# A change to a kernel

A Trainium2 kernel in Tile for eight cores. Each change is traced through the code before it is run; then its result is given, and at the end why.

## The inputs

From the reference program:

~~~python
kernel_name = 'mk_early_fusion_d1_tok_img768_r4_a8b857'
~~~

The reference program's inputs, by name, type and shape, before any split over the cores:

~~~text
x: bfloat16 [32, 224, 224, 3]
txt: bfloat16 [32, 77, 192]
L0_tok_W: bfloat16 [3840, 192]
L0_tok_b: bfloat16 [192]
L0_attn_ln_w: bfloat16 [192]
L0_attn_w_comp: bfloat16 [192, 128]
L0_attn_w_qkv: bfloat16 [128, 576]
L0_attn_w_reso: bfloat16 [128, 48]
L0_attn_qn_w: bfloat16 [16]
L0_attn_kn_w: bfloat16 [16]
L0_attn_w_outgate: bfloat16 [128, 192]
L0_attn_head_decay: bfloat16 [12]
L0_attn_temperature: bfloat16 [1]
L0_attn_w_proj: bfloat16 [192, 192]
L0_attn_memn_w: bfloat16 [192]
L0_attn_ffn_ln_w: bfloat16 [192]
L0_attn_w1: bfloat16 [192, 512]
L0_attn_w2: bfloat16 [192, 512]
L0_attn_w3: bfloat16 [512, 192]
L0_ffn_router_w: bfloat16 [8, 192]
L0_ffn_w1: bfloat16 [8, 192, 768]
L0_ffn_b1: bfloat16 [8, 768]
L0_ffn_w2: bfloat16 [8, 768, 192]
L0_ffn_b2: bfloat16 [8, 192]
~~~

## The kernel

This version passes the check below.

~~~python
from contextlib import ExitStack, nullcontext
import numpy as np
import concourse.bass as bass
import concourse.tile as tile
from concourse import mybir
F32 = mybir.dt.float32
F16 = mybir.dt.float16
BF16 = mybir.dt.bfloat16
I32 = mybir.dt.int32
ALU = mybir.AluOpType
ACT = mybir.ActivationFunctionType
AX = mybir.AxisListType
ENG = mybir.EngineType
CORES = ("core_a", "core_b", "hbm")
BLOCKS = ((0, 1), (2, 3), (4, 5), (6, 7), (8,))
NB = len(BLOCKS)
ATTN_AT, ATTN_LEN = (0, 12, 35, 60, 85), (50, 60, 60, 60, 55)
MOE_AT, MOE_LEN = {0: 50, 1: 75, 4: 150}, {0: 30, 1: 30, 4: 12}
SPARSE = ((2, 3),)
SPARSE_AT, SPARSE_LEN = (122,), (33,)
NS = 4
NSLOT = (2 * 128 * NS - 8) // 128 + 8
ROW = 256
NCOL = 1152
def input_shard_spec():
    return {
        "x": (CORES, None, None, None),
        "txt": (CORES, None, None),
    }
def _constants():
    p = np.arange(128)
    ident = np.eye(128)
    causal = (p[:, None] <= p[None, :]).astype(np.float64)
    block = causal * ((p[:, None] // 32) == (p[None, :] // 32))
    km = np.zeros((128, 4, 17))
    km[p, p // 32, :] = (p % 32 < 16)[:, None]
    c16 = np.concatenate([ident, causal, block, km.reshape(128, -1)], axis=1).astype(np.float16)
    pos = np.stack([p, 128 + p, 256 + p % 32], 1)
    inv = 1.0 / 10000.0 ** (np.arange(0, 16, 2) / 16.0)
    fr = pos[:, :, None] * inv[None, None, :]
    cos = np.concatenate([np.cos(fr), np.cos(fr)], -1)
    sin = np.concatenate([-np.sin(fr), np.sin(fr)], -1)
    misc = -np.stack([(p % 16 < 8), (p % 16 >= 8)], 1).astype(np.float64)
    c32 = np.concatenate(
        [cos.reshape(128, -1), sin.reshape(128, -1), pos + 1.0, misc, np.tile(8.0 ** np.arange(7), (128, 1))], axis=1
    ).astype(np.float32)
    return c16, c32
def kernel(tc: tile.TileContext, ins: dict, outs: list) -> None:
    nc = tc.nc
    out = outs[0]
    V, A, G, PE = nc.vector, nc.scalar, nc.gpsimd, nc.tensor
    c16_np, c32_np = _constants()
    c16_d = nc.inline_tensor(c16_np, name="c16_tab")
    c32_d = nc.inline_tensor(c32_np, name="c32_tab")
    def bc(ap, axis, n):
        ap = ap.unsqueeze(axis)
        shape = list(ap.shape)
        shape[axis] = n
        return ap.to_broadcast(shape)
    with (
        tc.sbuf_pool(name="const", bufs=1) as cp,
        tc.sbuf_pool(name="big", bufs=1) as bp,
        tc.tile_pool(name="dram", bufs=1, space=bass.MemoryType.DRAM) as dp_,
        tc.psum_pool(name="psa", bufs=3) as pa_pool,
        tc.psum_pool(name="psb", bufs=2) as pb_pool,
        tc.psum_pool(name="psd", bufs=1) as pd_pool,
        tc.psum_pool(name="psw", bufs=2) as pw_pool,
    ):
        def ps(dtype=F32, b=1):
            pool = pb_pool if b % 2 else pa_pool
            return pool.tile([128, 512 if dtype == F32 else 1024], dtype, name="ps_t", tag="ps")
        def psd():
            return pd_pool.tile([128, 512], F32, name="pd_t", tag="pd")
        def ps2():
            return pw_pool.tile([128, 512], F32, name="pw_t", tag="pw")
        stack = ExitStack()
        patch = ExitStack()
        xp_ = patch.enter_context(tc.sbuf_pool(name="patch", bufs=1))
        xs = xp_.tile([56, 2, 14, 384], BF16, name="xs")
        xv = ins["x"].rearrange("i (y t p) (g x) c -> (i y) t p g (x c)", y=14, t=2, g=14)
        xsv = xs[:].rearrange("q t g (p f) -> q t p g f", p=8)
        wraw = xp_.tile([128, 2, 15, 192], BF16, name="wraw")
        wv = ins["L0_tok_W"].rearrange("(t p k) d -> p t k d", t=2, p=128)
        txs = cp.tile([77, 4, 192], BF16, name="txs")
        c16 = cp.tile([128, c16_np.shape[1]], F16, name="c16")
        c32 = cp.tile([128, c32_np.shape[1]], F32, name="c32")
        wcb = cp.tile([96, 2, 128], BF16, name="wcb")
        wall = cp.tile([128, 816], BF16, name="wall")
        wpb = cp.tile([96, 2, 192], BF16, name="wpb")
        wfb = cp.tile([96, 2, 1024], BF16, name="wfb")
        w3b = cp.tile([128, 4, 192], BF16, name="w3b")
        rwb = cp.tile([8, 192], BF16, name="rwb")
        b2b = cp.tile([8, 192], BF16, name="b2b")
        m1a = bp.tile([128, 8, 768], BF16, name="m1a")
        m1b = bp.tile([128, 8, 768], BF16, name="m1b")
        m2 = bp.tile([128, 8, 6, 192], BF16, name="m2")
        nc.sync.dma_start(c16[:], c16_d[:])
        nc.scalar.dma_start(c32[:], c32_d[:])
        for p in range(8):
            (nc.sync, nc.scalar)[p % 2].dma_start(xsv[:, 0, p], xv[:, 0, p])
        nc.scalar.dma_start(wraw[:, 0], wv[:, 0])
        nc.scalar.dma_start(wraw[:, 1], wv[:, 1])
        for p in range(8):
            nc.sync.dma_start(xsv[:, 1, p], xv[:, 1, p])
        nc.sync.dma_start(txs[:], ins["txt"].rearrange("i t d -> t i d"))
        nc.sync.dma_start(wcb[:], ins["L0_attn_w_comp"].rearrange("(m p) n -> p m n", p=96))
        nc.sync.dma_start(wall[:, 0:576], ins["L0_attn_w_qkv"][:])
        nc.sync.dma_start(wall[:, 576:768], ins["L0_attn_w_outgate"][:])
        nc.sync.dma_start(wall[:, 768:816], ins["L0_attn_w_reso"][:])
        nc.sync.dma_start(wpb[:], ins["L0_attn_w_proj"].rearrange("(m p) n -> p m n", p=96))
        nc.sync.dma_start(wfb[:, :, 0:512], ins["L0_attn_w1"].rearrange("(m p) n -> p m n", p=96))
        nc.sync.dma_start(wfb[:, :, 512:1024], ins["L0_attn_w2"].rearrange("(m p) n -> p m n", p=96))
        nc.sync.dma_start(rwb[:], ins["L0_ffn_router_w"][:])
        nc.sync.dma_start(b2b[:], ins["L0_ffn_b2"][:])
        nc.sync.dma_start(w3b[:], ins["L0_attn_w3"].rearrange("(m p) n -> p m n", p=128))
        G.tensor_copy(m1a[0:1, 0, 0:1], xs[0:1, 1, 0, 336:337])
        G.tensor_copy(m1b[0:1, 0, 0:1], xs[0:1, 1, 0, 336:337])
        G.tensor_copy(m2[0:1, 0, 0, 0:1], xs[0:1, 1, 0, 336:337])
        V.memset(m1b[64:128].rearrange("p e f -> p (e f)").bitcast(F32), 0.0)
        nc.sync.dma_start(m1b[64:65], ins["L0_ffn_b1"][:].unsqueeze(0))
        nc.sync.dma_start(m1a[:], ins["L0_ffn_w1"][:, 0:128].rearrange("e p f -> p e f"))
        nc.sync.dma_start(m1b[0:64], ins["L0_ffn_w1"][:, 128:192].rearrange("e p f -> p e f"))
        for e in range(0, 8, 2):
            nc.sync.dma_start(m2[:, e:e + 2], ins["L0_ffn_w2"][e:e + 2].rearrange("e (j p) d -> p e j d", p=128))
        id16 = c16[:, 0:128]
        causal = c16[:, 128:256]
        blockm = c16[:, 256:384]
        kvm = c16[:, 384:384 + 68]
        cosv = c32[:, 0:48].rearrange("p (s d) -> p s d", s=3)
        sinv = c32[:, 48:96].rearrange("p (s d) -> p s d", s=3)
        posv = c32[:, 96:99]
        pow8 = c32[0:1, 101:108]
        nL, nR = (c32[:, 99 + j:100 + j] for j in range(2))
        def vec2(name, src):
            t = cp.tile([96, 2], BF16, name=name + "_b")
            nc.gpsimd.dma_start(t[:], src.rearrange("(m p) -> p m", p=96), allow_slow_non_contiguous=True)
            f = cp.tile([96, 2], F32, name=name)
            G.tensor_copy(f[:], t[:])
            return f
        tokb = vec2("tokb", ins["L0_tok_b"])
        lnw = vec2("lnw", ins["L0_attn_ln_w"])
        memw = vec2("memw", ins["L0_attn_memn_w"])
        ffw = vec2("ffw", ins["L0_attn_ffn_ln_w"])
        def bvec(name, src, n):
            t = cp.tile([128, n], BF16, name=name + "_b")
            nc.gpsimd.dma_start(t[:], src.partition_broadcast(128))
            f = cp.tile([128, n], F32, name=name)
            G.tensor_copy(f[:], t[:])
            return f
        qw = bvec("qw", ins["L0_attn_qn_w"][:], 16)
        kw = bvec("kw", ins["L0_attn_kn_w"][:], 16)
        hdec = bvec("hdec", ins["L0_attn_head_decay"][:], 12)
        temp = bvec("temp", ins["L0_attn_temperature"][:], 1)
        idb = cp.tile([128, 128], BF16, name="idb")
        V.tensor_copy(idb[:], id16)
        dummy = psd()
        def warm(rhs, n):
            with tc.high_priority(offset=-100000):
                for _ in range(n):
                    PE.matmul(dummy[:, 0:rhs.shape[-1]], lhsT=id16, rhs=rhs, start=True, stop=True)
        warm(c16[:, 0:452], 22)
        def rsqrt(y, x, n):
            xi = x.bitcast(I32)
            t = wk.tile([128, 72], I32, name="rs_t", tag="rs_t")
            y0 = wk.tile([128, 72], I32, name="rs_y", tag="rs_y")
            u = wk.tile([128, 72], F32, name="rs_u", tag="rs_u")
            V.tensor_scalar(t[:, :n], xi, 1, None, ALU.logical_shift_right)
            V.tensor_scalar(y0[:, :n], t[:, :n], -1.0, float(0x5F3759DF), ALU.mult, ALU.add)
            cur = y0[:, :n].bitcast(F32)
            for it in range(2):
                V.scalar_tensor_tensor(u[:, :n], cur, -0.5, x, ALU.mult, ALU.mult)
                V.tensor_tensor(u[:, :n], u[:, :n], cur, ALU.mult)
                nxt = y if it == 1 else cur
                V.scalar_tensor_tensor(nxt, u[:, :n], 1.5, cur, ALU.add, ALU.mult)
                cur = nxt
        w5 = wraw[:].rearrange("p t (k c) d -> p t k c d", k=5)
        fw, wL, wR, wG, cL, cR = (
            xp_.tile([128, 2, 3, 192], F16, name="w_" + n) for n in ("in", "l", "r", "g", "cl", "cr"))
        for t in range(2):
            W0, W1, W2, W3, W4 = (w5[:, t, k] for k in range(5))
            WP, WQ = (W1, W3) if t == 0 else (W2, W4)
            s12, s34, hp_ = (
                xp_.tile([128, 3, 192], F16, name="s%d" % n, tag="s%d" % n, bufs=2) for n in range(3))
            with tc.high_priority(offset=1000):
                G.tensor_tensor(hp_[:], W0, WP, ALU.add)
                G.tensor_tensor(wG[:, t], hp_[:], WQ, ALU.add)
            V.tensor_tensor(s12[:], W1, W2, ALU.add)
            V.tensor_tensor(s34[:], W3, W4, ALU.add)
            V.tensor_tensor(fw[:, t], W0, s12[:], ALU.add)
            V.tensor_tensor(fw[:, t], fw[:, t], s34[:], ALU.add)
            V.scalar_tensor_tensor(wL[:, t], s34[:], nL, fw[:, t], ALU.mult, ALU.add)
            V.scalar_tensor_tensor(wR[:, t], s12[:], nR, fw[:, t], ALU.mult, ALU.add)
            V.scalar_tensor_tensor(cL[:, t], WQ, nL, wG[:, t], ALU.mult, ALU.add)
            V.scalar_tensor_tensor(cR[:, t], WP, nR, wG[:, t], ALU.mult, ALU.add)
        xT = xp_.tile([128, 6, 14, 56], BF16, name="xT")
        for t in range(2):
            xg = xs[:, t].rearrange("q g (f c) -> q g c f", c=3)
            for c in range(3):
                pt = pw_pool.tile([128, 1024], BF16, name="pt", tag="pw")
                for g in range(14):
                    PE.transpose(pt[:, g * 56:(g + 1) * 56], xg[:, g, c], idb[0:56, 0:56])
                src = pt[:, 0:784].rearrange("p (g q) -> p g q", g=14)
                A.copy(xT[:, 3 * t + c], src)
                warm(xT[:, 3 * t + c].rearrange("p g q -> p (g q)")[:, 0:256], 6)
        hT = bp.tile([96, 2, NCOL], F16, name="hT")
        V.memset(hT[:, :, 1024:1152], 0.0)
        acc = {}
        for m in range(2):
            for hf in range(2):
                acc[m, hf] = ps(b=(2 * m + hf) // 3)
        started = set()
        def tmm(m, hf, oap, lhsT, rhs, last=False):
            st = (m, hf) not in started
            started.add((m, hf))
            PE.matmul(oap, lhsT=lhsT, rhs=rhs, start=st, stop=last, skip_group_check=True)
        for ck in range(6):
            t, c = divmod(ck, 3)
            gs = slice(1, 14) if t == 0 else slice(0, 13)
            ge = 0 if t == 0 else 13
            xv4 = xT[:, ck].rearrange("p g (i y) -> p g i y", y=14)
            last = ck == 5
            for m in range(2):
                ms = slice(96 * m, 96 * m + 96)
                a0_, a1_ = (acc[m, hf][0:96, 0:392].rearrange("p (g i y) -> p g i y", g=7, i=4) for hf in range(2))
                tmm(m, 0, a0_[:, 1:7, :, gs], fw[:, t, c, ms], xv4[:, 1:7, :, gs])
                tmm(m, 1, a1_[:, 0:6, :, gs], fw[:, t, c, ms], xv4[:, 7:13, :, gs])
                tmm(m, 0, a0_[:, 0, :, gs], wL[:, t, c, ms], xv4[:, 0, :, gs])
                tmm(m, 1, a1_[:, 6, :, gs], wR[:, t, c, ms], xv4[:, 13, :, gs])
                tmm(m, 0, a0_[:, 1:7, :, ge], wG[:, t, c, ms], xv4[:, 1:7, :, ge])
                tmm(m, 1, a1_[:, 0:6, :, ge], wG[:, t, c, ms], xv4[:, 7:13, :, ge])
                tmm(m, 0, a0_[:, 0, :, ge], cL[:, t, c, ms], xv4[:, 0, :, ge], last)
                tmm(m, 1, a1_[:, 6, :, ge], cR[:, t, c, ms], xv4[:, 13, :, ge], last)
        for m in range(2):
            hv = hT[:, m, 0:1024].rearrange("p (i t) -> p i t", i=4)[:, :, 0:196].rearrange(
                "p i (y g) -> p g i y", y=14)
            for hf in range(2):
                av = acc[m, hf][0:96, 0:392].rearrange("p (g i y) -> p g i y", g=7, i=4)
                ho = hv[:, 7 * hf:7 * hf + 7]
                if m == 0:
                    V.tensor_scalar(ho, av, tokb[:, m:m + 1], None, ALU.add)
                else:
                    A.activation(ho, av, ACT.Identity, bias=tokb[:, m:m + 1])
        tp = ps(BF16)
        tpv = tp[0:96, 0:640].rearrange("p (m i t) -> p m i t", m=2, i=4)
        for m in range(2):
            for i in range(4):
                PE.transpose(tpv[:, m, i, 0:77], txs[:, i, 96 * m:96 * m + 96], idb[0:77, 0:77])
        for m in range(2):
            A.copy(hT[:, m, 0:1024].rearrange("p (i t) -> p i t", i=4)[:, :, 196:256], tpv[:, m, :, 0:60])
            A.copy(hT[:, m, 1024:1152].rearrange("p (i t) -> p i t", i=4)[:, :, 0:17], tpv[:, m, :, 60:77])
        patch.close()
        wk = stack.enter_context(tc.sbuf_pool(name="work", bufs=2, reuse_waits="tile"))
        wqk = cp.tile([128, 384], BF16, name="wqk")
        G.tensor_copy(wqk[:].rearrange("p (s d h) -> p s h d", s=2, d=16),
                      wall[:, 0:384].rearrange("p (s h d) -> p s h d", s=2, h=12))
        wl = cp.tile([96, 2, 128], F16, name="wl")
        for m in range(2):
            V.tensor_scalar(wl[:, m], wcb[:, m], lnw[:, m:m + 1], 0.5, ALU.mult, ALU.mult)
        ones = cp.tile([96, 96], F16, name="ones")
        V.memset(ones[:], 1.0)
        pm = ps()
        for m in range(2):
            PE.matmul(pm[0:96, 0:128], lhsT=ones[:], rhs=wl[:, m], start=m == 0, stop=m == 1)
        wcc = cp.tile([96, 2, 128], F16, name="wcc")
        for m in range(2):
            V.scalar_tensor_tensor(wcc[:, m], pm[0:96, 0:128], -1.0 / 192.0, wl[:, m], ALU.mult, ALU.add)
        wp = cp.tile([96, 2, 192], F16, name="wp")
        wf = cp.tile([96, 2, 1024], F16, name="wf")
        for m in range(2):
            V.tensor_scalar(wp[:, m], wpb[:, m], memw[:, m:m + 1], 0.5, ALU.mult, ALU.mult)
            V.tensor_scalar(wf[:, m], wfb[:, m], ffw[:, m:m + 1], None, ALU.mult)
        rp = ps(BF16)
        PE.transpose(rp[:, 0:8], rwb[:, 0:128], idb[0:8, 0:8])
        PE.transpose(rp[0:64, 8:16], rwb[:, 128:192], idb[0:8, 0:8])
        rT = cp.tile([128, 2, 8], BF16, name="rT")
        V.tensor_copy(rT[:, 0], rp[:, 0:8])
        V.tensor_copy(rT[0:64, 1], rp[0:64, 8:16])
        ctab = cp.tile([128, 3, 2, 16, 12], F16, name="ctab")
        stab = cp.tile([128, 3, 2, 16, 12], F16, name="stab")
        for j, w in enumerate((qw, kw)):
            cw = cp.tile([128, 3, 16], F16, name="cw%d" % j)
            sw = cp.tile([128, 3, 16], F16, name="sw%d" % j)
            G.tensor_tensor(cw[:], cosv, bc(w[:], 1, 3), ALU.mult)
            G.tensor_tensor(sw[:, :, 0:8], sinv[:, :, 0:8], bc(w[:, 8:16], 1, 3), ALU.mult)
            G.tensor_tensor(sw[:, :, 8:16], sinv[:, :, 8:16], bc(w[:, 0:8], 1, 3), ALU.mult)
            G.tensor_copy(ctab[:, :, j], bc(cw[:], 3, 12))
            G.tensor_copy(stab[:, :, j], bc(sw[:], 3, 12))
        dk = cp.tile([128, 12], F32, name="dk")
        A.activation(dk[:], hdec[:], ACT.Tanh, scale=0.5)
        V.tensor_scalar(dk[:], dk[:], 0.325, 0.625, ALU.mult, ALU.add)
        V.tensor_scalar(dk[:], dk[:], 1e-5, 0.999, ALU.max, ALU.min)
        dtt = cp.tile([128, 12], F32, name="dtt")
        V.tensor_scalar(dtt[:], dk[:], -1.0, 1.0, ALU.mult, ALU.add)
        lnd = cp.tile([128, 12], F32, name="lnd")
        A.activation(lnd[:], dk[:], ACT.Ln)
        dtab = cp.tile([128, 3, 24], F32, name="dtab")
        for j in range(3):
            A.activation(dtab[:, j, 0:12], lnd[:], ACT.Exp, scale=posv[:, j:j + 1])
        dtmp = cp.tile([128, 3, 12], F32, name="dtmp")
        V.tensor_scalar(dtmp[:], dtab[:, :, 0:12], 1e-8, None, ALU.add)
        V.reciprocal(dtmp[:], dtmp[:])
        V.tensor_tensor(dtab[:, :, 12:24], dtmp[:], bc(dtt[:], 1, 3), ALU.mult)
        dtb = cp.tile([128, 3, 24], BF16, name="dtb")
        V.tensor_copy(dtb[:], dtab[:])
        yTa = bp.tile([128, NCOL], F16, name="yTa")
        yTb = bp.tile([128, NCOL], F16, name="yTb")
        with tc.high_priority(offset=-1000):
            G.memset(yTb[64:128, :], 0.0)
            G.memset(yTb[64:65, :], 1.0)
        kv = bp.tile([128, 4, 2, 3, 68], BF16, name="kv")
        accs = bp.tile([128, 9, 192], F32, name="accs")
        wes = bp.tile([128, 9, 8], F32, name="wes")
        qd = bp.tile([128, 9, 24, 32], BF16, name="qd")
        vg = bp.tile([128, 9, 12, 17], F16, name="vg")
        with tc.high_priority(offset=-1000):
            G.memset(qd[:, :, :, 16:32], 0.0)
            G.memset(vg[:, :, :, 16:17], 1.0)
        res = bp.tile([128, 9, 192], BF16, name="res")
        rowset = []
        for g in range(len(SPARSE)):
            rowset.append((
                bp.tile([128, NS, ROW], F16, name="yr%d" % g),
                dp_.tile([NS * 128, ROW], F16, name="ybuf%d" % g),
                dp_.tile([NSLOT * 128, 192], BF16, name="obuf%d" % g),
                cp.tile([128, NS, 2, 8], F32, name="hot%d" % g),
                cp.tile([128, NS, 8], F32, name="rank%d" % g),
                cp.tile([128, NS, 2], F32, name="wk2%d" % g),
                cp.tile([128, NS + 1, 8], F16, name="macc%d" % g)))
        iti = cp.tile([128, 128], I32, name="iti")
        iota8 = cp.tile([128, 8], F32, name="iota8")
        first8 = cp.tile([128, 8], F32, name="first8")
        iota128 = cp.tile([128, 128], F16, name="iota128")
        edge = cp.tile([128, NSLOT + 1], F32, name="edge")
        token = cp.tile([128, NS, 2], F32, name="token")
        slots = cp.tile([1, NSLOT], F32, name="slots")
        ones8 = cp.tile([128, 8], F32, name="ones8")
        ones128 = cp.tile([128, 128], F16, name="ones128")
        with tc.high_priority(offset=-2000):
            for yr, *_, macc in rowset:
                G.memset(yr[:, :, 192:193], 1.0)
                G.memset(yr[:, :, 193:256], 0.0)
                G.memset(macc[:, 0], 0.0)
            G.iota(iti[:], [[1, 128]], base=0, channel_multiplier=0)
            G.tensor_copy(iota8[:], iti[:, 0:8])
            G.tensor_copy(iota128[:], iti[:])
            G.tensor_scalar(first8[:], iota8[:], 128.0, -1.0, ALU.mult, ALU.add)
            G.tensor_scalar(edge[:], iti[:, 0:NSLOT + 1], 128.0, None, ALU.mult)
            G.tensor_copy(slots[:], iti[0:1, 0:NSLOT])
            iti2 = cp.tile([128, NS, 2], I32, name="iti2")
            G.iota(iti2[:], [[128, NS], [0, 2]], base=0, channel_multiplier=1)
            G.tensor_copy(token[:], iti2[:])
            G.memset(ones8[:], 1.0)
            G.memset(ones128[:], 1.0)
        mhalf = cp.tile([128, 8], F32, name="mhalf")
        G.memset(mhalf[:], -0.5)
        def attn(b):
            ts = BLOCKS[b]
            TB = len(ts)
            i0 = ts[0]
            ib = slice(i0, i0 + TB)
            pb_ = slice(2, 3) if i0 == 8 else slice(0, 2)
            bcol = 128 * i0
            hx = wk.tile([128, TB, 192], F16, name="hx", tag="hx")
            hp = ps(F16, b)
            for j in range(TB):
                for m in range(2):
                    PE.transpose(hp[:, 192 * j + 96 * m:192 * j + 96 * m + 96],
                                 hT[:, m, bcol + 128 * j:bcol + 128 * j + 128], id16[0:96, 0:96])
            A.copy(hx[:].rearrange("p t d -> p (t d)"), hp[:, 0:192 * TB])
            zp = ps(b=b)
            for j in range(TB):
                for m in range(2):
                    PE.matmul(zp[:, 128 * j:128 * j + 128], lhsT=hT[:, m, bcol + 128 * j:bcol + 128 * j + 128],
                              rhs=wcc[:, m], start=m == 0, stop=m == 1, skip_group_check=True)
            st = wk.tile([128, TB, 2], F32, name="st", tag="st")
            for j in range(TB):
                s6 = wk.tile([128, 6], F32, name="s6", tag="s6", bufs=4)
                V.bn_stats(s6[:], hx[:, j])
                V.bn_aggr(st[:, j], s6[:])
            rx = wk.tile([128, 2, TB], F32, name="rx", tag="rx")
            rs = wk.tile([128, 2, TB], F32, name="rs", tag="rs")
            G.tensor_scalar(rx[:, 1], st[:, :, 1], 1.0 + 1e-6, 1e-11, ALU.mult, ALU.add)
            G.tensor_scalar(rx[:, 0], st[:, :, 1], 1e-5, None, ALU.add)
            G.tensor_tensor(rs[:], rx[:], mhalf[:, 0:2 * TB].rearrange("p (a t) -> p a t", a=2), ALU.pow)
            zh = wk.tile([128, TB, 128], F16, name="zh", tag="zh")
            V.tensor_tensor(zh[:], zp[:, 0:128 * TB].rearrange("p (t d) -> p t d", t=TB), bc(rs[:, 1], 2, 128), ALU.mult)
            tz = wk.tile([128, TB, 128], F16, name="tz", tag="tz")
            A.activation(tz[:], zh[:], ACT.Tanh)
            lat = wk.tile([128, TB, 128], F16, name="lat", tag="lat")
            V.scalar_tensor_tensor(lat[:], tz[:], 1.0, zh[:], ALU.add, ALU.mult)
            xa = wk.tile([128, TB, 192], F16, name="xa", tag="xa")
            for j in range(TB):
                G.tensor_scalar(xa[:, j], hx[:, j], st[:, j, 0:1], rs[:, 0, j:j + 1], ALU.subtract, ALU.mult)
            G.tensor_tensor(accs[:, ib], hx[:], xa[:], ALU.add)
            yield
            lp = ps(F16, b)
            for j in range(TB):
                PE.transpose(lp[:, 128 * j:128 * j + 128], lat[:, j], id16)
            latT = wk.tile([128, 128 * TB], F16, name="latT", tag="latT")
            A.copy(latT[:], lp[:, 0:128 * TB])
            qk = wk.tile([128, TB, 2, 16, 12], F16, name="qk", tag="qk", bufs=1)
            ssq = wk.tile([128, TB, 24], F32, name="ssq", tag="ssq")
            tg = wk.tile([128, TB, 240], F16, name="tg", tag="tg")
            sog = wk.tile([128, TB, 192], F16, name="sog", tag="sog")
            vt = wk.tile([128, TB, 192], F16, name="vt", tag="vt")
            for j in range(TB):
                lj = latT[:, 128 * j:128 * j + 128]
                q_ps = ps(b=b)
                PE.matmul(q_ps[:, 0:384], lhsT=lj, rhs=wqk[:], start=True, stop=True)
                sq = wk.tile([128, 2, 16, 12], F32, name="sq", tag="sq")
                A.activation(sq[:].rearrange("p s d h -> p (s d h)"), q_ps[:, 0:384], ACT.Square, scale=0.25)
                A.copy(qk[:, j].rearrange("p s d h -> p (s d h)"), q_ps[:, 0:384])
                V.tensor_reduce(ssq[:, j].rearrange("p (s h) -> p s h", s=2), sq[:].rearrange("p s d h -> p s h d"), AX.X,
                                ALU.add)
                v_ps = ps(b=b)
                PE.matmul(v_ps[:, 0:432], lhsT=lj, rhs=wall[:, 384:816], start=True, stop=True)
                A.activation(tg[:, j], v_ps[:, 192:432], ACT.Tanh, scale=0.5)
                A.copy(vt[:, j], v_ps[:, 0:192])
                V.scalar_tensor_tensor(sog[:, j], tg[:, j, 0:192], 1.0, v_ps[:, 192:384], ALU.add, ALU.mult)
                yield
            rq = wk.tile([128, TB * 24], F16, name="rq", tag="rq")
            V.tensor_scalar(ssq[:], ssq[:], 1e-6, None, ALU.add)
            rsqrt(rq[:], ssq[:].rearrange("p t h -> p (t h)"), 24 * TB)
            th = tg[:, :, 192:240].rearrange("p t (h c) -> p t h c", c=4)
            dph = wk.tile([128, TB, 12], F32, name="dph", tag="dph")
            a0 = wk.tile([128, TB, 12], F32, name="a0", tag="a0")
            a1 = wk.tile([128, TB, 12], F32, name="a1", tag="a1")
            gate = wk.tile([128, TB, 12], F32, name="gate", tag="gate")
            G.tensor_tensor(dph[:], th[:, :, :, 1], th[:, :, :, 3], ALU.subtract)
            G.tensor_scalar(a0[:], th[:, :, :, 0], 0.5, 0.5, ALU.mult, ALU.add)
            G.tensor_scalar(a1[:], th[:, :, :, 2], 0.5, 0.5, ALU.mult, ALU.add)
            G.tensor_tensor(a0[:], a0[:], a1[:], ALU.mult)
            qn = wk.tile([128, 2 * TB, 16, 12], F16, name="qn", tag="qn")
            q4 = qk[:].rearrange("p t s d h -> p (t s) d h")
            V.tensor_tensor(qn[:], q4, bc(rq[:].rearrange("p (s h) -> p s h", h=12), 2, 16), ALU.mult)
            t1 = wk.tile([128, 2 * TB, 16, 12], F16, name="t1", tag="t1")
            t2 = wk.tile([128, 2 * TB, 16, 12], F16, name="t2", tag="t2")
            ct = ctab[:, pb_].rearrange("p t s d h -> p (t s) d h")
            sn = stab[:, pb_].rearrange("p t s d h -> p (t s) d h")
            V.tensor_tensor(t1[:], qn[:], ct, ALU.mult)
            V.tensor_tensor(t2[:, :, 0:8], qn[:, :, 8:16], sn[:, :, 0:8], ALU.mult)
            V.tensor_tensor(t2[:, :, 8:16], qn[:, :, 0:8], sn[:, :, 8:16], ALU.mult)
            yield
            V.tensor_tensor(t1[:], t1[:], t2[:], ALU.add)
            V.tensor_scalar(t2[:], t1[:], 0.0, None, ALU.min)
            ex = A.activation(qn[:], t2[:], ACT.Exp)
            with tc.issue_after(getattr(ex, "ins", ex)):
                A.activation(dph[:], dph[:], ACT.Sin, scale=float(np.pi / 4))
            G.tensor_scalar(t1[:], t1[:], 1.0, None, ALU.add)
            G.tensor_tensor(dph[:], dph[:], dph[:], ALU.mult)
            G.tensor_scalar(dph[:], dph[:], -2.0, 1.0, ALU.mult, ALU.add)
            G.tensor_tensor(a0[:], a0[:], dph[:], ALU.mult)
            G.tensor_scalar(a0[:], a0[:], temp[:, 0:1], None, ALU.mult)
            A.activation(a0[:], a0[:], ACT.Tanh, scale=0.5)
            G.tensor_scalar(gate[:], a0[:], 0.6, 0.5, ALU.mult, ALU.add)
            G.tensor_scalar(gate[:], gate[:], 0.05, 0.95, ALU.max, ALU.min)
            V.tensor_tensor(t1[:], t1[:], qn[:], ALU.max)
            yield
            V.tensor_tensor(
                qd[:, ib, :, 0:16].rearrange("p t (s h) d -> p (t s) d h", s=2), t1[:],
                bc(dtb[:, pb_].rearrange("p t (s h) -> p (t s) h", s=2), 2, 16), ALU.mult)
            G.tensor_tensor(vg[:, ib, :, 0:16].rearrange("p t h d -> p (t h) d"),
                            vt[:].rearrange("p t (h d) -> p (t h) d", d=16),
                            bc(gate[:].rearrange("p t h -> p (t h)"), 2, 16), ALU.mult)
            on = wk.tile([128, TB, 192], F16, name="on", tag="on")
            so = wk.tile([128, TB], F32, name="so", tag="so")
            yield
            for j, i in enumerate(ts):
                tq, tk = ps(BF16, b), ps(BF16, b)
                for c in range(3):
                    PE.transpose(tq[:, 128 * c:128 * c + 128], qd[:, i, 4 * c:4 * c + 4].rearrange("p h d -> p (h d)"),
                                 idb[:])
                    PE.transpose(tk[:, 128 * c:128 * c + 128],
                                 qd[:, i, 12 + 4 * c:16 + 4 * c].rearrange("p h d -> p (h d)"), idb[:])
                qT = wk.tile([128, 3, 128], BF16, name="qT", tag="qT")
                kT = wk.tile([128, 3, 128], BF16, name="kT", tag="kT")
                A.copy(qT[:].rearrange("p c t -> p (c t)"), tq[:, 0:384])
                V.tensor_copy(kT[:].rearrange("p c t -> p (c t)"), tk[:, 0:384])
                S = wk.tile([128, 4, 3, 128], BF16, name="S", tag="S")
                mk = blockm if i == 8 else causal
                for r in range(4):
                    sp = ps(b=b)
                    rows = slice(32 * r, 32 * r + 32)
                    for c in range(3):
                        PE.matmul(sp[:, 128 * c:128 * c + 128], lhsT=kT[rows, c], rhs=qT[rows, c],
                                  start=True, stop=True, skip_group_check=True)
                    sv = sp[:, 0:384].rearrange("p (n t) -> p n t", n=3)
                    if r % 2 == 0 or i == 8:
                        V.tensor_tensor(S[:, r], sv, bc(mk, 1, 3), ALU.mult)
                    else:
                        A.copy(S[:, r], sv)
                        G.affine_select(S[:, r], S[:, r], pattern=[[0, 3], [1, 128]], compare_op=ALU.is_ge, fill=0.0,
                                        base=0, channel_multiplier=-1)
                yield
                op = ps(b=b)
                first = True
                if i == 8:
                    for im in range(4):
                        po = slice(32 * im, 32 * im + 32)
                        for c in range(3):
                            PE.matmul(op[po, 68 * c:68 * c + 68], lhsT=qT[:, c, po], rhs=kv[:, im, 1, c],
                                      start=c == 0, stop=False, skip_group_check=True)
                    first = False
                elif i % 2 == 1:
                    for c in range(3):
                        PE.matmul(op[:, 68 * c:68 * c + 68], lhsT=qT[:, c], rhs=kv[:, i // 2, 0, c],
                                  start=first, stop=False, skip_group_check=True)
                        first = False
                for h in range(12):
                    PE.matmul(op[:, 17 * h:17 * h + 17], lhsT=S[:, h % 4, h // 4], rhs=vg[:, i, h], start=first,
                              stop=h == 11, skip_group_check=True)
                    first = False
                if i < 8:
                    im, half = divmod(i, 2)
                    kp = ps(b=b)
                    srcs = [i] if half == 0 else [i - 1, i]
                    for n, s in enumerate(srcs):
                        for c in range(3):
                            PE.matmul(kp[:, 68 * c:68 * c + 68],
                                      lhsT=qd[:, s, 12 + 4 * c:16 + 4 * c].rearrange("p h d -> p (h d)"),
                                      rhs=vg[:, s, 4 * c:4 * c + 4].rearrange("p h d -> p (h d)"),
                                      start=n == 0 and c == 0, stop=n == len(srcs) - 1, skip_group_check=True)
                    V.tensor_tensor(kv[:, im, half], kp[:, 0:204].rearrange("p (c n) -> p c n", c=3),
                                    bc(kvm, 1, 3), ALU.mult)
                o3 = op[:, 0:204].rearrange("p (h e) -> p h e", e=17)
                den = wk.tile([128, 12], F32, name="den", tag="den")
                V.tensor_scalar(den[:], o3[:, :, 16], 1e-5, None, ALU.max)
                V.reciprocal(den[:], den[:])
                V.tensor_tensor(on[:, j].rearrange("p (h e) -> p h e", e=16), o3[:, :, 0:16], bc(den[:], 2, 16), ALU.mult)
                junk = wk.tile([128, 192], F16, name="junk", tag="junk")
                A.activation(junk[:], on[:, j], ACT.Square, scale=float(192.0 ** -0.5), accum_out=so[:, j:j + 1])
                yield
            ro = wk.tile([128, TB], F32, name="ro", tag="ro")
            G.tensor_scalar(so[:], so[:], 1e-6, None, ALU.add)
            G.tensor_tensor(ro[:], so[:], mhalf[:, 0:TB], ALU.pow)
            ot = ps(F16, b)
            for j in range(TB):
                for m in range(2):
                    PE.transpose(ot[0:96, 128 * (TB * m + j):128 * (TB * m + j) + 128], on[:, j, 96 * m:96 * m + 96], id16)
            oT = wk.tile([96, 2, 128 * TB], F16, name="oT", tag="oT")
            A.copy(oT[:].rearrange("p m t -> p (m t)"), ot[0:96, 0:256 * TB])
            x1 = wk.tile([128, TB, 192], F32, name="x1", tag="x1", bufs=1)
            so2 = wk.tile([128, TB], F32, name="so2", tag="so2")
            for j, i in enumerate(ts):
                ap_ = ps(b=b)
                for m in range(2):
                    PE.matmul(ap_[:, 0:192], lhsT=oT[:, m, 128 * j:128 * j + 128], rhs=wp[:, m], start=m == 0, stop=m == 1)
                at = wk.tile([128, 192], F32, name="at", tag="at")
                V.scalar_tensor_tensor(at[:], ap_[:, 0:192], ro[:, j:j + 1], sog[:, j], ALU.mult, ALU.mult)
                V.tensor_tensor(x1[:, j], at[:], xa[:, j], ALU.add)
                G.tensor_tensor(accs[:, i], at[:], accs[:, i], ALU.add)
                junk2 = wk.tile([128, 192], F16, name="junk2", tag="junk")
                A.activation(junk2[:], x1[:, j], ACT.Square, scale=float(192.0 ** -0.5), accum_out=so2[:, j:j + 1])
            yield
            ro2 = wk.tile([128, TB], F32, name="ro2", tag="ro2")
            G.tensor_scalar(so2[:], so2[:], 1e-6, None, ALU.add)
            G.tensor_tensor(ro2[:], so2[:], mhalf[:, 0:TB], ALU.pow)
            xn = wk.tile([128, TB, 192], F16, name="xn", tag="xn")
            for j in range(TB):
                V.tensor_scalar(xn[:, j], x1[:, j], ro2[:, j:j + 1], None, ALU.mult)
            xt = ps(F16, b)
            for j in range(TB):
                for m in range(2):
                    PE.transpose(xt[0:96, 128 * (TB * m + j):128 * (TB * m + j) + 128], xn[:, j, 96 * m:96 * m + 96], id16)
            xnT = wk.tile([96, 2, 128 * TB], F16, name="xnT", tag="xnT")
            A.copy(xnT[:].rearrange("p m t -> p (m t)"), xt[0:96, 0:256 * TB])
            yield
            nt = 128 * TB
            gT = wk.tile([128, 4, nt], F16, name="gT", tag="gT", bufs=1)
            for fc in range(4):
                pa, pb = ps(b=b), ps(b=b)
                for m in range(2):
                    PE.matmul(pa[:, 0:nt], lhsT=wf[:, m, 128 * fc:128 * fc + 128], rhs=xnT[:, m],
                              start=m == 0, stop=m == 1)
                for m in range(2):
                    PE.matmul(pb[:, 0:nt], lhsT=wf[:, m, 512 + 128 * fc:640 + 128 * fc], rhs=xnT[:, m],
                              start=m == 0, stop=m == 1)
                sa = wk.tile([128, nt], F16, name="sa", tag="sa")
                A.activation(sa[:], pa[:, 0:nt], ACT.Tanh, scale=0.5)
                V.scalar_tensor_tensor(sa[:], sa[:], 1.0, pa[:, 0:nt], ALU.add, ALU.mult)
                V.tensor_tensor(gT[:, fc], pb[:, 0:nt], sa[:], ALU.mult)
                yield
            mv = wk.tile([128, TB, 2], F32, name="mv", tag="mv")
            for j, i in enumerate(ts):
                fp = ps(b=b)
                for fc in range(4):
                    PE.matmul(fp[:, 0:192], lhsT=gT[:, fc, 128 * j:128 * j + 128], rhs=w3b[:, fc],
                              start=fc == 0, stop=fc == 3)
                V.scalar_tensor_tensor(accs[:, i], fp[:, 0:192], 0.5, accs[:, i], ALU.mult, ALU.add)
                s6 = wk.tile([128, 6], F32, name="s6b", tag="s6", bufs=4)
                V.bn_stats(s6[:], accs[:, i])
                V.bn_aggr(mv[:, j], s6[:])
            yield
            rv = wk.tile([128, TB], F32, name="rv", tag="rv")
            G.tensor_scalar(rv[:], mv[:, :, 1], 1e-5, None, ALU.add)
            G.tensor_tensor(rv[:], rv[:], mhalf[:, 0:TB], ALU.pow)
            group = [g for g, blocks in enumerate(SPARSE) if b in blocks]
            sparse = len(group) > 0
            if sparse:
                yr, ybuf, obuf, hot, rank, wk2, macc = rowset[group[0]]
                T0 = BLOCKS[SPARSE[group[0]][0]][0]
                js = slice(i0 - T0, i0 - T0 + TB)
                y = yr[:, js]
            else:
                y = wk.tile([128, TB, 192], F16, name="y", tag="y", bufs=1)
            for j, i in enumerate(ts):
                V.tensor_scalar(y[:, j, 0:192], accs[:, i], mv[:, j, 0:1], rv[:, j:j + 1], ALU.subtract, ALU.mult)
            if sparse:
                nc.sync.dma_start(ybuf[:].rearrange("(j p) c -> p j c", p=128)[:, js], yr[:, js])
            bs = slice(bcol, bcol + nt)
            yp = ps(F16, b)
            for j in range(TB):
                PE.transpose(yp[:, 128 * j:128 * j + 128], y[:, j, 0:128], id16)
                PE.transpose(yp[0:64, nt + 128 * j:nt + 128 * j + 128], y[:, j, 128:192], id16)
            V.tensor_copy(yTa[:, bs], yp[:, 0:nt])
            A.copy(yTb[0:64, bs], yp[0:64, nt:2 * nt])
            yield
            lg = ps(b=b)
            for j in range(TB):
                cs = slice(bcol + 128 * j, bcol + 128 * j + 128)
                PE.matmul(lg[:, 8 * j:8 * j + 8], lhsT=yTa[:, cs], rhs=rT[:, 0], start=True, stop=False,
                          skip_group_check=True)
                PE.matmul(lg[:, 8 * j:8 * j + 8], lhsT=yTb[0:64, cs], rhs=rT[0:64, 1], start=False, stop=True,
                          skip_group_check=True)
            ls = wk.tile([128, TB, 8], F32, name="ls", tag="ls")
            mx = wk.tile([128, TB, 8], F32, name="mx", tag="mx")
            V.tensor_copy(ls[:].rearrange("p t e -> p (t e)"), lg[:, 0:8 * TB])
            for j in range(TB):
                V.max(mx[:, j], ls[:, j])
            w8 = wes[:, ib]
            if not sparse:
                nb = wk.tile([128, TB], F32, name="nb", tag="nb")
                tw = wk.tile([128, TB, 8], F32, name="tw", tag="tw")
                V.tensor_tensor(nb[:], mx[:, :, 0], mx[:, :, 1], ALU.add)
                V.scalar_tensor_tensor(tw[:], ls[:], 2.0, bc(nb[:], 2, 8), ALU.mult, ALU.subtract)
                A.activation(tw[:], tw[:], ACT.Tanh, scale=0.5)
                ge = wk.tile([128, TB, 8], F32, name="ge", tag="ge")
                V.tensor_tensor(ge[:], ls[:], bc(mx[:, :, 1], 2, 8), ALU.is_ge)
                V.tensor_scalar(tw[:], tw[:], 0.5, 0.5, ALU.mult, ALU.add)
                V.tensor_tensor(w8, tw[:], ge[:], ALU.mult)
            else:
                ix = wk.tile([128, TB, 8], mybir.dt.uint32, name="ix", tag="ix")
                for j in range(TB):
                    V.max_index(ix[:, j], mx[:, j], ls[:, j])
                ixf = wk.tile([128, TB, 2], F32, name="ixf", tag="ixf")
                V.tensor_copy(ixf[:], ix[:, :, 0:2])
                V.tensor_tensor(hot[:, js].rearrange("p t k e -> p (t k) e"), bc(iota8[:], 1, 2 * TB),
                                bc(ixf[:].rearrange("p t k -> p (t k)"), 2, 8), ALU.is_equal)
                both = wk.tile([128, TB, 8], F16, name="both", tag="both")
                V.tensor_tensor(both[:], hot[:, js, 0], hot[:, js, 1], ALU.add)
                rk = ps(b=b)
                for j in range(TB):
                    n = i0 - T0 + j
                    V.tensor_tensor(macc[:, n + 1], macc[:, n], both[:, j], ALU.add)
                    PE.matmul(rk[:, 8 * j:8 * j + 8], lhsT=causal, rhs=both[:, j], start=True, stop=False,
                              skip_group_check=True)
                    PE.matmul(rk[:, 8 * j:8 * j + 8], lhsT=ones128[:], rhs=macc[:, n], start=False, stop=True,
                              skip_group_check=True)
                V.tensor_copy(rank[:, js].rearrange("p t e -> p (t e)"), rk[:, 0:8 * TB])
                dm = wk.tile([128, TB, 1], F32, name="dm", tag="dm")
                V.tensor_tensor(dm[:], mx[:, :, 0:1], mx[:, :, 1:2], ALU.subtract)
                A.activation(dm[:], dm[:], ACT.Tanh, scale=0.5)
                for k in range(2):
                    G.tensor_scalar(wk2[:, js, k:k + 1], dm[:], 0.5 - k, 0.5, ALU.mult, ALU.add)
                w2_ = wk.tile([128, TB, 8], F32, name="w2_", tag="w2_")
                G.tensor_tensor(w2_[:], hot[:, js, 1], bc(wk2[:, js, 1], 2, 8), ALU.mult)
                G.tensor_tensor(w8, hot[:, js, 0], bc(wk2[:, js, 0], 2, 8), ALU.mult)
                G.tensor_tensor(w8, w8, w2_[:], ALU.add)
            w16 = wk.tile([128, TB, 8], F16, name="w16", tag="w16")
            V.tensor_copy(w16[:], w8)
            wt = ps(F16, b)
            for j in range(TB):
                PE.transpose(wt[0:8, 128 * j:128 * j + 128], w16[:, j], id16)
            wT = wk.tile([8, nt], F16, name="wT", tag="wT")
            A.copy(wT[:], wt[0:8, 0:nt])
            for j, i in enumerate(ts):
                bpm = ps(b=b)
                PE.matmul(bpm[:, 0:192], lhsT=wT[:, 128 * j:128 * j + 128], rhs=b2b[:], start=True, stop=True)
                bw = wk.tile([128, 192], F32, name="bw", tag="at")
                A.copy(bw[:], bpm[:, 0:192])
                G.tensor_tensor(accs[:, i], bw[:], accs[:, i], ALU.add)
            yield
        groups = [list(range(8))]
        ov = out.rearrange("(r i) t d -> t r i d", i=4)
        def finish(b):
            ts = BLOCKS[b]
            n = len(ts)
            ev = wk.tile([128, 8, n * 192], BF16, name="ev", tag="ev", bufs=2)
            with tc.collective(replica_groups=groups, shared_outs=[ev[:]], sems=1) as cc:
                (recv,) = cc.sems
                inc = cc.remote_dma_broadcast_einops(
                    ev[:], res[:, ts[0]:ts[0] + n].rearrange("p t d -> p (t d)"), remote_sem=recv,
                    repeat="R p f -> S p R f")
                cc.wait_inc(recv, inc, acquire=[ev[:]])
            for j, i in enumerate(ts):
                if i < 8:
                    im, half = divmod(i, 2)
                    nc.sync.dma_start(ov[128 * half:128 * half + 128, :, im], ev[:, :, 192 * j:192 * j + 192])
                else:
                    for im in range(4):
                        (nc.sync, nc.scalar)[im % 2].dma_start(ov[256:273, :, im], ev[32 * im:32 * im + 17, :, 192 * j:192 * j + 192])
        def moe(b):
            ts = BLOCKS[b]
            nt = 128 * len(ts)
            bs = slice(128 * ts[0], 128 * ts[0] + nt)
            hh = {}
            def up(e, k):
                if k == 0:
                    hh[e] = wk.tile([128, 6, nt], BF16, name="hh", tag="hh", bufs=2)
                w = ps2()
                for s in range(2):
                    fs = slice(256 * k + 128 * s, 256 * k + 128 * s + 128)
                    wo = w[:, nt * s:nt * s + nt]
                    PE.matmul(wo, lhsT=m1a[:, e, fs], rhs=yTa[:, bs], start=True, stop=False, skip_group_check=True)
                    PE.matmul(wo, lhsT=m1b[:, e, fs], rhs=yTb[:, bs], start=False, stop=True, skip_group_check=True)
                A.activation(hh[e][:, 2 * k:2 * k + 2].rearrange("p s t -> p (s t)"), w[:, 0:2 * nt], ACT.Gelu)
            def down(e, j):
                i = ts[j]
                dp = psd()
                for f in range(6):
                    PE.matmul(dp[:, 0:192], lhsT=hh[e][:, f, 128 * j:128 * j + 128], rhs=m2[:, e, f],
                              start=f == 0, stop=f == 5)
                dst = accs[:, i] if e < 7 else res[:, i]
                V.scalar_tensor_tensor(dst, dp[:, 0:192], wes[:, i, e:e + 1], accs[:, i], ALU.mult, ALU.add)
            for k in range(3):
                up(0, k)
                yield
            for e in range(8):
                for k in range(3):
                    if e < 7:
                        up(e + 1, k)
                    if k < len(ts):
                        down(e, k)
                    yield
        def experts(g):
            yr, ybuf, obuf, hot, rank, wk2, macc = rowset[g]
            T0 = BLOCKS[SPARSE[g][0]][0]
            with tc.high_priority(offset=2000):
                cn = ps(b=1)
                PE.matmul(cn[:, 0:8], lhsT=ones128[:], rhs=macc[:, NS], start=True, stop=True)
                full = wk.tile([128, 8, NS], F32, name="full", tag="full", bufs=1)
                V.tensor_tensor(full[:], bc(cn[:, 0:8], 2, NS), bc(edge[:, 0:NS], 1, 8), ALU.is_gt)
                nt_ = wk.tile([128, 3, 8], F32, name="nt_", tag="nt_", bufs=1)
                V.tensor_reduce(nt_[:, 0], full[:], AX.X, ALU.add)
                V.tensor_scalar(nt_[:, 0], nt_[:, 0], 1.0, -1.0, ALU.max, ALU.add)
                V.tensor_tensor_scan(nt_[:, 1], ones8[:], nt_[:, 0], 0.0, ALU.mult, ALU.add)
                V.tensor_tensor(nt_[:, 2], nt_[:, 1], nt_[:, 0], ALU.subtract)
                V.tensor_tensor(nt_[:, 2], nt_[:, 2], iota8[:], ALU.subtract)
                V.tensor_scalar(nt_[:, 2], nt_[:, 2], 128.0, 896.0, ALU.mult, ALU.add)
                at_ = wk.tile([128, NS, 8], F32, name="at_", tag="at_", bufs=1)
                V.scalar_tensor_tensor(at_[:], rank[:], 128.5, bc(nt_[:, 2], 1, NS), ALU.is_gt, ALU.mult)
                V.tensor_tensor(at_[:], at_[:], rank[:], ALU.add)
                V.tensor_tensor(at_[:], at_[:], bc(first8[:], 1, NS), ALU.add)
                pick = wk.tile([128, NS, 2, 8], F32, name="pick", tag="pick", bufs=1)
                V.tensor_tensor(pick[:], hot[:], bc(at_[:], 2, 2), ALU.mult)
                row = wk.tile([128, NS * 2], F32, name="row", tag="row", bufs=1)
                V.tensor_reduce(row[:], pick[:].rearrange("p t k e -> p (t k) e"), AX.X, ALU.add)
                ge_ = wk.tile([128, 2 * NS, NSLOT + 1], F32, name="ge_", tag="ge_", bufs=1)
                V.tensor_tensor(ge_[:], bc(row[:], 2, NSLOT + 1), bc(edge[:], 1, 2 * NS), ALU.is_ge)
                hi = wk.tile([128, 2 * NS], F32, name="hi", tag="hi", bufs=1)
                V.tensor_reduce(hi[:], ge_[:, :, 1:NSLOT + 1], AX.X, ALU.add)
                lo = wk.tile([128, 2 * NS], F32, name="lo", tag="lo", bufs=1)
                V.scalar_tensor_tensor(lo[:], hi[:], -128.0, row[:], ALU.mult, ALU.add)
                G.tensor_tensor(ge_[:, :, 0:NSLOT], ge_[:, :, 0:NSLOT], ge_[:, :, 1:NSLOT + 1], ALU.subtract)
                tb = wk.tile([128, 2 * NS, NSLOT], F16, name="tb", tag="tb", bufs=1)
                G.tensor_tensor(tb[:], ge_[:, :, 0:NSLOT], bc(token[:].rearrange("p t k -> p (t k)"), 2, NSLOT), ALU.mult)
                tab = ps(b=1)
                for n in range(2 * NS):
                    oh = wk.tile([128, 128], F16, name="oh", tag="oh", bufs=4)
                    V.tensor_scalar(oh[:], iota128[:], lo[:, n:n + 1], None, ALU.is_equal)
                    PE.matmul(tab[:, 0:NSLOT], lhsT=oh[:], rhs=tb[:, n], start=n == 0, stop=n == 2 * NS - 1)
                who = wk.tile([128, NSLOT], mybir.dt.uint32, name="who", tag="who", bufs=1)
                V.tensor_copy(who[:], tab[:, 0:NSLOT])
                past = wk.tile([1, NSLOT - 8, 8], F32, name="past", tag="past", bufs=1)
                V.tensor_tensor(past[:], bc(slots[:, 0:NSLOT - 8], 2, 8), bc(nt_[0:1, 1], 1, NSLOT - 8), ALU.is_ge)
                ex_ = wk.tile([1, NSLOT - 8], F32, name="ex_", tag="ex_", bufs=1)
                V.tensor_reduce(ex_[:], past[:], AX.X, ALU.add)
                wx = wk.tile([1, NSLOT - 8], F32, name="wx", tag="wx", bufs=1)
                V.scalar_tensor_tensor(wx[:], ex_[:], 7.0, pow8, ALU.min, ALU.mult)
                wi = wk.tile([1, 1], I32, name="wi", tag="wi", bufs=1)
                with nc.allow_low_precision("whole numbers below 2**21"):
                    V.tensor_reduce(wi[:], wx[:], AX.X, ALU.add)
                packed = nc.values_load(
                    wi[0:1, 0:1], engines=[ENG.PE], min_val=0, max_val=8 ** (NSLOT - 8) - 1,
                    skip_runtime_bounds_check_because="digits below 8 in base 8, by the min above")
                which = [(packed >> (3 * n)) & 7 for n in range(NSLOT - 8)]
                rowi = wk.tile([128, NS * 2], mybir.dt.uint32, name="rowi", tag="rowi", bufs=1)
                V.tensor_copy(rowi[:], row[:])
            st_ = {}
            def load(s):
                yg = wk.tile([128, ROW], F16, name="yg", tag="yg", bufs=5)
                G.indirect_dma_start(yg[:], None, ybuf[:], bass.IndirectOffsetOnAxis(who[:, s:s + 1], 0))
                st_[s] = [yg]
            def pick_w(t, e):
                return t[:, e] if isinstance(e, int) else t[:, e].rearrange("p o f -> p (o f)")
            def turn(s):
                yg = st_[s][0]
                tp_ = ps(F16, 1)
                for m in range(2):
                    PE.transpose(tp_[:, 128 * m:128 * m + 128], yg[:, 128 * m:128 * m + 128], id16)
                yt = wk.tile([128, 2, 128], F16, name="yt", tag="yt", bufs=3)
                V.tensor_copy(yt[:].rearrange("p m t -> p (m t)"), tp_[:, 0:256])
                st_[s] += [yt]
            def up(s, hf):
                if hf == 0:
                    h_ = wk.tile([128, 6, 128], BF16, name="hs", tag="hs", bufs=3)
                    e = s if s < 8 else bass.ds(which[s - 8], 1)
                    st_[s] += [h_, e]
                yg, yt, h_, e = st_[s]
                w = ps2()
                for c in range(3):
                    fs = slice(384 * hf + 128 * c, 384 * hf + 128 * c + 128)
                    wo = w[:, 128 * c:128 * c + 128]
                    for m, mt in enumerate((m1a, m1b)):
                        PE.matmul(wo, lhsT=pick_w(mt, e)[:, fs], rhs=yt[:, m],
                                  start=m == 0, stop=m == 1, skip_group_check=True)
                A.activation(h_[:, 3 * hf:3 * hf + 3].rearrange("p s t -> p (s t)"), w[:, 0:384], ACT.Gelu)
            def down(s):
                yg, yt, h_, e = st_.pop(s)
                dp = ps(b=1) if s % 2 else psd()
                for f in range(6):
                    PE.matmul(dp[:, 0:192], lhsT=h_[:, f],
                              rhs=pick_w(m2[:, :, f], e), start=f == 0, stop=f == 5)
                og = wk.tile([128, 192], BF16, name="og", tag="og", bufs=3)
                V.tensor_copy(og[:], dp[:, 0:192])
                nc.sync.dma_start(obuf[128 * s:128 * s + 128], og[:])
            for s in range(4):
                load(s)
            turn(0)
            yield
            for s in range(NSLOT + 1):
                if s + 4 < NSLOT:
                    load(s + 4)
                if s + 1 < NSLOT:
                    turn(s + 1)
                if s < NSLOT:
                    up(s, 0)
                    up(s, 1)
                if s > 0:
                    down(s - 1)
                yield
            for b in SPARSE[g]:
                ob = wk.tile([128, 2, 2, 192], BF16, name="ob", tag="ob", bufs=2)
                for i in BLOCKS[b]:
                    j = i - T0
                    for k in range(2):
                        G.indirect_dma_start(ob[:, j % 2, k], None, obuf[:],
                                             bass.IndirectOffsetOnAxis(rowi[:, 2 * j + k:2 * j + k + 1], 0))
                for i in BLOCKS[b]:
                    j = i - T0
                    V.scalar_tensor_tensor(accs[:, i], ob[:, j % 2, 0], wk2[:, j, 0:1], accs[:, i], ALU.mult, ALU.add)
                    V.scalar_tensor_tensor(res[:, i], ob[:, j % 2, 1], wk2[:, j, 1:2], accs[:, i], ALU.mult, ALU.add)
                finish(b)
                yield
        plan = []
        for b in range(NB):
            plan.append((ATTN_AT[b], 0, (), attn(b), ATTN_LEN[b] / 22.0, -b))
            if b in MOE_AT:
                plan.append((MOE_AT[b], 1, (b,), moe(b), MOE_LEN[b] / 27.0, 1))
        for g in range(len(SPARSE)):
            plan.append((SPARSE_AT[g], 1, (), experts(g), SPARSE_LEN[g] / (NSLOT + 5.0), 1))
        while plan:
            plan.sort(key=lambda q: q[:3])
            t, kind, done, gen, dt, pr = plan.pop(0)
            with tc.high_priority(offset=2000 if pr == 0 else 500) if pr <= 0 else nullcontext():
                step = next(gen, "end")
            if step == "end":
                for b in done:
                    finish(b)
                continue
            plan.append((t + dt, kind, done, gen, dt, pr))
        stack.close()
~~~

## The check

Each version is built for the chip and then run in the instruction-level simulator with its race detector on. The run must end, and the outputs must be finite and agree with the reference within bounds. A version can fail by a data race, a semaphore race, a deadlock, NaN or inf, wrong values, a read of memory that it has not written, or a refusal by the build. The simulator fills memory that was never written with NaN and refuses most reads of bytes that still belong to an earlier tile. Tile gives a tile its slot at its first write; tiles of one tag take their slots in the order in which the code first writes them, while other ready work may be reordered; a deadlock over slots is found when the kernel is built.

## Change 1, to the kernel above

~~~diff
--- before.py
+++ after.py
@@ -14,7 +14,7 @@
 CORES = ("core_a", "core_b", "hbm")
 BLOCKS = ((0, 1), (2, 3), (4, 5), (6, 7), (8,))
 NB = len(BLOCKS)
-ATTN_AT, ATTN_LEN = (0, 12, 35, 60, 85), (50, 60, 60, 60, 55)
+ATTN_AT, ATTN_LEN = (0, 12, 35, 60, 70), (50, 60, 60, 60, 50)
 MOE_AT, MOE_LEN = {0: 50, 1: 75, 4: 150}, {0: 30, 1: 30, 4: 12}
 SPARSE = ((2, 3),)
 SPARSE_AT, SPARSE_LEN = (122,), (33,)
@@ -807,7 +807,7 @@
                     e = s if s < 8 else bass.ds(which[s - 8], 1)
                     st_[s] += [h_, e]
                 yg, yt, h_, e = st_[s]
-                w = ps2()
+                w = ps2() if s % 2 else ps(b=0)
                 for c in range(3):
                     fs = slice(384 * hf + 128 * c, 384 * hf + 128 * c + 128)
                     wo = w[:, 128 * c:128 * c + 128]
~~~

### Trace

1. Hunks.
 - `ATTN_AT[4]` goes from 85 to 70 and `ATTN_LEN[4]` from 55 to 50. This alters where `attn(4)` (i = 8, TB = 1) interleaves with `attn(3)` (i = 6, 7). It touches `kv` and the `wk` tags that both blocks use.
 - In `experts`, `up` takes `w` from `ps(b=0)` (pool `psa`, tag `ps`, 3 slots) for even `s`, and from `ps2()` for odd `s`.

2. Step clocks. The loop pops the smallest `t` and adds `dt`. Block 3 runs segment k at 60 + 2.727k, and block 4 at 70 + 2.273k.
 - Block 3 segments (TB = 2): 0 head; 1, 2 the q/v loop; 3 rotary; 4 exp; 5 `qd`; 6 S and 7 op/kv for i = 6; 8 S and 9 op/kv for i = 7; 10 `x1`; 11 `xn`; 12–15 `gT` for fc 0–3; 16 `mv`.
 - Block 4 segments (TB = 1): 0; 1; 2 rotary; 3; 4; 5 S; 6 op; 7 `x1`; 8 `xn`; 9–12 `gT` for fc 0–3; 13 `mv`.

3. Does block 4 still read `kv` after it is written? `rhs=kv[:, im, 1, c]` for im = 0..3 stands in segment 6, at 70 + 13.64 = 83.64. `kv[:, 3, 1]` is written by `V.tensor_tensor(kv[:, im, half], ...)` for i = 7 in segment 9, at 60 + 24.55 = 84.55. The read is traced first. No other line writes `kv[:, 3, 1]`, so those bytes are unwritten at the matmul. With the old numbers the read stood at 85 + 6 × 2.5 = 100. This is a real fault, which shows when the simulator runs.

4. Do the one-slot tags still work? `qk` (`bufs=1`): block 3's last read is at segment 3 (68.2), and block 4 writes it at 72.3. That is orderly.
 `x1` (`bufs=1`): block 4 writes at 85.9 and reads last at 88.2, while block 3 first writes at 87.3. Block 3's write must wait for block 4's `xn`. That needs `xn` (two slots) and block 4's own `ro2` and `so2`, none of which is held behind block 3's `x1`. Other ready work may pass, so there is no cycle here.

5. `gT` (`bufs=1`) with `sa` (default `bufs=2`). Each fc writes `sa` with Tanh, updates it, then `V.tensor_tensor(gT[:, fc], pb[:, 0:nt], sa[:], ALU.mult)` is the last reader of `sa`.
 - Block 4: fc0 at 90.45, fc1 at 92.73, fc2 at 95.00, fc3 at 97.27; `gT` is read last at segment 13, 99.55.
 - Block 3: fc0 at 92.73, fc1 at 95.45, fc2 at 98.18.
 
 Block 4 first writes `gT` at 90.45 and owns its only slot. Block 3's `gT` must wait for block 4's `fp` matmuls, which read all four chunks.

6. Is `sa` then available for block 4's fc3? In code order the `sa` tiles are b4 fc0, then b4 fc1 and b3 fc0 (a near tie in either order), b4 fc2, b3 fc1, b4 fc3.
 - b3 fc0's Tanh reads only `pa`, so it takes a slot. Its release needs block 3's `gT` write, which is blocked.
 - b4 fc1 and fc2 pass through the other slot and release it.
 - b3 fc1 takes that slot. Its `pa` has room: `psb` has two slots, one held by b3 fc0's `pb`. It too waits for `gT`.
 - b4 fc3 now finds both `sa` slots held by block 3.
 
 The cycle closes: b4 fc3's `sa` waits for b3 fc0's `sa`; that waits for block 3's `gT`; that waits for block 4's `gT` to be released; that waits for b4 fc3. Reordering cannot help, because tiles of one tag are first written in code order, so b4 fc3 cannot overtake b3 fc1.

7. Was this overlap present before? With 85 and 2.5, block 4's fc0 stood at 107.5, after block 3's segment 16 at 103.6. Blocks 2 and 3 are 25 apart: block 2's segment 16 is at 78.6 and block 3's segment 12 at 92.7. The cycle is new.

8. Second hunk. `ps(b=0)` yields a `[128, 512]` F32 tile, one 2 KiB bank. `w[:, 128 * c:...]` for c = 0..2 uses 384 columns and fits. The three groups run one after another, each starting with `start=m == 0`; a later start clears bits, and by the Trainium skill's PSUM page not data, so finished sums stay. Gelu reads `w[:, 0:384]` promptly and frees it. Nothing here holds a `psa` slot while waiting on another `psa` tile. This hunk is harmless.

9. Weighing. There are two certain faults, both from the first hunk: the early read of `kv[:, 3, 1]`, visible only in simulation, and the slot cycle of `gT` and `sa` between blocks 3 and 4, found while the kernel is built. The build comes first, so the forecast is a deadlock over slots, with the unwritten read behind it.

Verdict before the run: it deadlocks (chance of passing: 2 in 100).

### Result

The version deadlocked.

~~~text
concourse.bass_interp.DeadlockException: Deadlock detected!
Tile gT_2744 (needed by I-2754, InstTensorTensor from kernel.py::581) is waiting for a slot of tag 'gT' (without tag= or offset=, a tile's tag is its name) of pool 'work' (bufs=1); all of that tag's slots are held by gT_2702.
Tile sa_2836 (needed by I-2837, InstActivation from kernel.py::579) is waiting for a slot of tag 'sa' (without tag= or offset=, a tile's tag is its name) of pool 'work' (bufs=2); all of that tag's slots are held by sa_2751, sa_2806.
Tile ps_t_2840 (needed by I-2842, InstMatmult from kernel.py::573) is waiting for a slot of tag 'ps' of pool 'psb' (bufs=2); all of that tag's slots are held by ps_t_2746, ps_t_2801.
If the tiles on a line above must be live at the same time, raise bufs= for their tag or give some of them another tag.
Core 0, ins I-2838, InstTensorScalarPtr from kernel.py::580 deadlocked waiting for instruction I-2837, InstActivation from kernel.py::579 to complete in instruction I-2838
Core 0, ins I-2839, InstTensorTensor from kernel.py::581 deadlocked waiting for instruction I-2838, InstTensorScalarPtr from kernel.py::580 to complete in instruction I-2839
Core 0, ins I-2843, InstMatmult from kernel.py::573 deadlocked waiting for instruction I-2842, InstMatmult from kernel.py::573 to start in instruction I-2843
Core 0, ins I-2844, InstMatmult from kernel.py::576 deadlocked waiting for instruction I-2842, InstMatmult from kernel.py::573 to start in instruction I-2844
Core 0, ins I-2845, InstMatmult from kernel.py::576 deadlocked waiting for instruction I-2844, InstMatmult from kernel.py::576 to start in instruction I-2845
Core 0, ins I-2845, InstMatmult from kernel.py::576 deadlocked waiting for instruction I-2842, InstMatmult from kernel.py::573 to start in instruction I-2845
Core 0, ins I-2847, InstActivation from kernel.py::579 deadlocked waiting for instruction I-2843, InstMatmult from kernel.py::573 to complete in instruction I-2847
[cut]
~~~

## Trying a fix

Trace step 6 found this cycle: `gT_2744` waits behind `gT_2702`, `sa_2836` behind `sa_2751` and `sa_2806`, and `ps_t_2840` behind `ps_t_2746` and `ps_t_2801`. Blocks 3 and 4 need separate `gT` slots; `x1` shares the overlap. Step 3's `kv` read must also follow its write.

~~~diff
--- before.py
+++ after.py
@@ -15,5 +15,5 @@
 BLOCKS = ((0, 1), (2, 3), (4, 5), (6, 7), (8,))
 NB = len(BLOCKS)
-ATTN_AT, ATTN_LEN = (0, 12, 35, 60, 70), (50, 60, 60, 60, 50)
+ATTN_AT, ATTN_LEN = (0, 12, 35, 60, 70), (50, 60, 60, 60, 55)
 MOE_AT, MOE_LEN = {0: 50, 1: 75, 4: 150}, {0: 30, 1: 30, 4: 12}
 SPARSE = ((2, 3),)
@@ -540,5 +540,5 @@
             oT = wk.tile([96, 2, 128 * TB], F16, name="oT", tag="oT")
             A.copy(oT[:].rearrange("p m t -> p (m t)"), ot[0:96, 0:256 * TB])
-            x1 = wk.tile([128, TB, 192], F32, name="x1", tag="x1", bufs=1)
+            x1 = wk.tile([128, TB, 192], F32, name="x1", tag="x1_%d" % TB, bufs=1)
             so2 = wk.tile([128, TB], F32, name="so2", tag="so2")
             for j, i in enumerate(ts):
@@ -567,5 +567,5 @@
             yield
             nt = 128 * TB
-            gT = wk.tile([128, 4, nt], F16, name="gT", tag="gT", bufs=1)
+            gT = wk.tile([128, 4, nt], F16, name="gT", tag="gT_%d" % TB, bufs=1)
             for fc in range(4):
                 pa, pb = ps(b=b), ps(b=b)
~~~

Block 4 still starts at 70, but its `kv` read is traced at 85.0, after block 3's write at 84.55. Separate tags remove the `gT` cycle and the `x1` overlap. The other tags hold at most two tiles across yields, within their slots. The added space is 768 + 1024 = 1792 bytes per partition, which a rough total leaves room for. The narrow 0.45 margin and an unforeseen third overlap remain as risks. Chance of passing: 88 in 100.

The patched version passed the check.

The pass confirms the patch as a whole; it was not run on a chip. The patch cures the slot cycle: start 70 stays, while the pace of 50 returns to 55 and space grows. The `x1` tag and the later `kv` read were not tested alone. Step 6 leaves out `ps_t_2840`'s wait. "The other tags hold at most two tiles across yields" is false: after a step of `experts` up to three loaded `yg` tiles still await their `turn`, within `bufs=5`.

## Why change 1 failed

The rule comes from the code (`gT` had `bufs=1`, `sa` the default 2) and the stated first-write order within a tag: a generator may not hold the last slot of a tag while another, blocked on it, can take every slot of a tag that the holder still needs. Before the change only timing protected these lines: block 4's first chunk stood at 107.5, after block 3's `fp` at 103.64.

On a chip. The build stops while the instructions are being ordered, so no program exists and nothing reaches a chip.

The trace in hindsight. The forecast of a deadlock was right. Steps 5 and 6 decided it and hold. Step 6 does not list the `psb` wait of block 3's third chunk, which follows from the same cycle.

Step 3's early read recounts, but no run showed it, because the build stopped first. The patched version does not have it: the read moves to 85.0. Step 8's finding that `ps(b=0)` is harmless is borne out at the patched version's times, since that version keeps the line.

To carry over. When a change moves the start or pace of interleaved generators, recompute when each tile that lives across yields, the `bufs=1` ones first, is first written and last read in both, and whether the blocked one can take every slot of a tag that the holder still needs. Check the same times for data passed from one generator to the other.
